# A change to a kernel

A Trainium2 kernel in raw Bass for eight cores. Each change is traced through the code before it is run; then its result is given, and at the end why.

## The inputs

From the reference program:

~~~python
kernel_name = 'mk_conv_preact_d1_conv_nchw128_cfd58e'
_drawn_inputs = setup_inputs
def setup_inputs(seed: int = 0):
    np.random.seed(seed)
    _w = jnp.asarray
    def _rec_inputs():
        import jax
        import jax.numpy as jnp
        _gk = jax.random.key(seed)
        x = -0.0003929 + 0.9999 * jax.random.normal(jax.random.fold_in(_gk, 1), (2, 128, 256, 256), jnp.float32)
        return x
    x = _rec_inputs()
    def _L0_conv_setup():
        import jax, jax.numpy as jnp
        import numpy as np
        BS = 4
        NH = 8
        DH = 32
        DIN = 128
        DOUT = 128
        H = 256
        W = 256
        B = 2
        key = jax.random.key(seed)
        k1, k2, k3 = jax.random.split(key, 3)
        x = jax.random.normal(k1, (B, DIN, H, W), jnp.float32)
        w_in = jax.random.normal(k2, (3 * NH * DH, DIN), jnp.float32) * 0.05
        b_in = jnp.full((3 * NH * DH,), 0.01, jnp.float32)
        w_out = jax.random.normal(k3, (DOUT, NH * DH), jnp.float32) * 0.05
        b_out = jnp.full((DOUT,), 0.01, jnp.float32)
        d = jnp.abs(jnp.arange(4 * BS, dtype=jnp.float32) - 2 * BS) ** 2.0
        vals = 1.0 / 16.0 * (d[:, None] + d[None, :]).reshape(-1)
        pce = jnp.tile(vals[None, :], (NH, 1)).astype(jnp.float32)
        return {'x': x, 'w_in': w_in, 'b_in': b_in, 'w_out': w_out, 'b_out': b_out, 'pce': pce}
    _L0_conv_all = _L0_conv_setup()
    _L0_conv_in = {k: v for k, v in _L0_conv_all.items() if k in ('w_in', 'b_in', 'w_out', 'b_out', 'pce', )}
    del _L0_conv_all
    return {
        "x": x,
        "L0_conv_w_in": _L0_conv_in["w_in"],
        "L0_conv_b_in": _L0_conv_in["b_in"],
        "L0_conv_w_out": _L0_conv_in["w_out"],
        "L0_conv_b_out": _L0_conv_in["b_out"],
        "L0_conv_pce": _L0_conv_in["pce"],
    }
def setup_inputs(seed=0):
    import zlib
    import numpy as np
    out = dict(_drawn_inputs(seed))
    spreads = {'L0_conv_b_in': (0.009999999776482582, 0.2), 'L0_conv_b_out': (0.009999999776482582, 0.2)}
    factors = {}
    for name, (base, spread) in spreads.items():
        noise = np.random.default_rng([zlib.crc32(name.encode()), seed]).standard_normal(out[name].shape)
        drawn = base * np.exp(spread * noise) if base else spread * noise
        out[name] = jnp.asarray(drawn.astype(out[name].dtype))
    for name, factor in factors.items():
        out[name] = (out[name] * factor).astype(out[name].dtype)
    return out
~~~

## The kernel

This version passes the check below. Parts that the changes do not touch are left out, as marked.

~~~python
from contextlib import ExitStack
import concourse.bass as bass
from concourse import mybir
from concourse.alu_op_type import AluOpType as ALU
BATCH, CH, HEIGHT, WIDTH = 2, 128, 256, 256
HEADS, HEAD_DIM, BLOCK = 8, 32, 4
GROUP_CH = 4
EPS = 1e-5
SCALE = HEAD_DIM ** -0.5
PARTS = 128
HG = 2
HPG = HEADS // HG
HD = HEADS * HEAD_DIM
QB = BLOCK * BLOCK
WIN = 3 * BLOCK
WIN_KEYS = WIN * WIN
GROUP_Q = HPG * QB
STRIP = 2 * BLOCK
KROWS = STRIP + 2 * BLOCK
SPAN = 4 * BLOCK
QUADS = WIDTH // SPAN
PAIRS = QUADS // 2
PAIR_TOKENS = 2 * STRIP * SPAN
PAIR_BLOCKS = 2 * SPAN // BLOCK
KCOLS = WIDTH + 2 * BLOCK
WB = WIN // BLOCK
KB = KROWS // BLOCK
KCB = KCOLS // BLOCK
TILE_CB = PARTS // (KB * QB)
TILES = KCB // TILE_CB
PIECE = 2 * SPAN
PIECES = WIDTH // PIECE
PIECE_TOKENS = PIECE * STRIP
PIECE_CB = PIECE // BLOCK
BAND_B = STRIP // BLOCK
CB_KEYS = BAND_B * QB
PLAIN_ROWS, BLOCKED_ROWS = 0, 1
BLOCKED = 1.0e30
BIG = 3.0e38
CORES = 8
CORES_PER_IMAGE = CORES // BATCH
OWN_ROWS = HEIGHT // CORES_PER_IMAGE
STRIPS = OWN_ROWS // STRIP
BANDS = STRIPS + 1
ALL_PIECES = BANDS * PIECES
ALL_QUADS = STRIPS * QUADS
STAT_ROWS = 4
STAT_BUFS = 8
STAT_LOADS = HEIGHT // STAT_ROWS
STAT_PIECE = 512
STAT_PIECES = STAT_ROWS * WIDTH // STAT_PIECE
STAT_PARTS = (0, 3 * STAT_LOADS // 4, STAT_LOADS)
PAIR_PLACES, QUAD_PLACES, TILES_OF_TWO = 12, 6, 3
WARM_UP, STAY_WARM = 40, 12
AHEAD = 3
EARLY = 2
def build(nc, x_image, x, x_own, w_in_t, b_in_c, w_out_t, b_out_c, pce, ident_d, group_avg_d, head_mask_d, edge_d, out):
    f32 = mybir.dt.float32
    f32r = mybir.dt.float32r
    ACT = mybir.ActivationFunctionType
    ctx = ExitStack()
    with ctx:
        def sb(name, shape, dtype=f32):
            return ctx.enter_context(nc.sbuf_tensor(name, shape, dtype))
        def pb(name):
            return ctx.enter_context(nc.psum_tensor(name, [PARTS, 512], f32))
        def sem(name):
            return ctx.enter_context(nc.semaphore(name))
        w_parts = sb("w_parts", [PARTS, 2, 3 * HD], f32r)
        w_out = sb("w_out", [PARTS, HG, CH])
        b_in = sb("b_in", [PARTS, 3 * HG])
        b_out = sb("b_out", [PARTS, 1])
        ident = sb("ident", [PARTS, PARTS])
        group_avg = sb("group_avg", [PARTS, 2, PARTS])
        head_mask = sb("head_mask", [PARTS, 2])
        edge_block = sb("edge_block", [PARTS, 2])
        zeros = sb("zeros", [PARTS, PARTS], mybir.dt.bfloat16)
        moments = sb("moments", [PARTS, 2, 2])
        var_eps = sb("var_eps", [PARTS, 1])
        minus_half = sb("minus_half", [PARTS, 1])
        norm = sb("norm", [PARTS, 3])
        b_all = sb("b_all", [PARTS, 3 * HG])
        bias_raw = sb("bias_raw", [PARTS, 2, WIN, WIN])
        bias_all = sb("bias_all", [PARTS, 2, 2, 3, WB, WB, QB])
        x_band = sb("x_band", [PARTS, 2, PIECES, PIECE_TOKENS])
        y_strip = sb("y_strip", [PARTS, 2, PAIRS, PAIR_TOKENS])
# ... lines 87 to 94 left out
            "p (b n) -> p b n", b=STAT_BUFS)
        q_diag = sb("q_diag", [PARTS, 2, HG, 2, 4, 2 * QB])
        stats = q_diag[:].rearrange("p j g r i q -> p (j g r i q)")[:, 0:STAT_LOADS * STAT_PIECES * 6].rearrange(
            "p (a s) -> p a s", s=6)
        probs = sb("probs", [PARTS, 2, 2, 2, 2 * WB, KB, QB])
        minus_max = sb("minus_max", [PARTS, 2, 8])
        row_sum = sb("row_sum", [PARTS, 2, 8])
        inv_sum = sb("inv_sum", [PARTS, 2, 8])
        pt_sb = sb("pt_sb", [PARTS, 2 * PAIR_PLACES, 2, HEADS, QB])
        o_left = sb("o_left_sb", [PARTS, HG * PAIR_TOKENS])
        o_sb = sb("o_sb", [PARTS, HG, PAIR_TOKENS])
        kq_bank, vy_bank = pb("kq_bank"), pb("vy_bank")
        o_bank = [pb("o_left"), pb("o_right")]
        s_bank = [pb("s_bank0"), pb("s_bank1")]
        t_bank, th_bank = pb("t_bank"), pb("th_bank")
        loaded_const, bias_in, bias_swapped = sem("loaded_const"), sem("bias_in"), sem("bias_swapped")
        stat_loaded = [sem(f"stat_loaded{n}") for n in range(STAT_BUFS)]
        stat_read = sem("stat_read")
        dve_step, pool_step, tables_ready = sem("dve_step"), sem("pool_step"), sem("tables_ready")
        avg_in, avg_out, var_ready, rstd_ready = sem("avg_in"), sem("avg_out"), sem("var_ready"), sem("rstd_ready")
        mean_ready, mean_seen, bias_ready = sem("mean_ready"), sem("mean_seen"), sem("bias_ready")
        out_bias_made, out_bias_ready = sem("out_bias_made"), sem("out_bias_ready")
        cleared_pool = sem("cleared_pool")
        x_loaded, y_loaded = [[sem(f"{name}{b}") for b in range(2)] for name in ("x_loaded", "y_loaded")]
        y_stored = sem("y_stored")
        xh_rounded, xh_split = sem("xh_rounded"), sem("xh_split")
        k_made, k_shifted, k_ready = sem("k_made"), sem("k_shifted"), sem("k_ready")
        q_made, q_biased, q_ready = sem("q_made"), sem("q_biased"), sem("q_ready")
        v_made, v_ready, v_shifted = sem("v_made"), sem("v_ready"), sem("v_shifted")
        v_placed = [sem("v_placed_even"), sem("v_placed_odd")]
        s_made, biased, exp_done, inverted, normed = (
            sem("s_made"), sem("biased"), sem("exp_done"), sem("inverted"), sem("normed"))
        t_made, pt_act, pt_dve = sem("t_made"), sem("pt_act"), sem("pt_dve")
        o_made, o_ready, o_added, y_made, y_ready = sem("o_made"), sem("o_ready"), sem("o_added"), sem("y_made"), sem("y_ready")
        N_CONST = 8
        N_BIAS = QB
        HALF_TILES = PIECE_CB // TILE_CB // 2
        V_MOVES = PIECE_CB // 2
        HALF = PARTS // TILE_CB
        def pt_place(J, pair):
            return J // 2 % 2 * PAIR_PLACES + J % 2 * QUAD_PLACES + TILES_OF_TWO * pair
        PAIR_TILES = 2 * SPAN // BLOCK // TILE_CB
        V_SHIFTS = TILE_CB
        START = 64
        def at(n):
            return n + START
        def piece_number(b, k):
            return 2 * k + b if b < 2 else b * PIECES + k
        def band_and_piece(n):
            return (n % 2, n // 2) if n < 2 * PIECES else divmod(n, PIECES)
        PIECE_AT = {J: AHEAD + J for J in range(QUADS)}
        PIECE_AT |= {QUADS + 2 + 2 * m: n for m, n in enumerate(range(AHEAD + QUADS, ALL_PIECES))}
        STEPS = ALL_QUADS + 3
        def pieces_made(J):
            return AHEAD + sum(at_J <= J for at_J in PIECE_AT)
        def outputs_made(J):
            return max(0, (J - 3) // 2)
        def piece_seen(G, col):
            return piece_number(G + 1, min(col // PIECE, PIECES - 1))
        def q_bank(n):
            return kq_bank if n >= AHEAD else o_bank[1]
        def slot(r, head):
            return head ^ 2 if r else head
        def window(par, i, r):
            return probs[:, par, i // 2, r, i % 2 * WB:(i % 2 + 1) * WB, r:r + WB, :].rearrange("p c b k -> p c (b k)")
        block = ctx.enter_context(nc.Block())
        @block.sync
        def _(sp):
            for produced in (*x_loaded, *y_loaded, y_stored, *v_placed, v_shifted):
                sp.sem_inc(produced, START)
            def load_band(b):
                if b >= 2:
                    sp.wait_ge(xh_split, at(piece_number(b - 2, PIECES - 1) + 1))
                sp.dma_start(x_band[:, b % 2], x[:, b]).then_inc(x_loaded[b % 2], 16)
            def load_y(G):
                sp.wait_ge(y_stored, at(16 * (G - 1)))
                sp.dma_start(y_strip[:, G % 2], x_own[:, G]).then_inc(y_loaded[G % 2], 16)
            def store_y(G, p0=0, p1=PAIRS):
                sp.wait_ge(y_ready, at(G * PAIRS + p1))
                sp.dma_start(out[:, G, p0:p1], y_strip[:, G % 2, p0:p1]).then_inc(y_stored, 16)
            def place_v(n):
                b, k = band_and_piece(n)
                sp.wait_ge(v_ready, at(n + 1))
                sp.wait_ge(v_placed[n % 2], at(16 * V_MOVES * (n // 2)))
                if b >= 2:
                    sp.wait_ge(v_shifted, at(16 * V_SHIFTS * ((b - 2) * PAIRS + min(k + 2, PAIRS))))
                row0 = 0 if b == 0 else CB_KEYS
                for cb in range(PIECE_CB // 2):
                    tile, to = divmod(1 + k * PIECE_CB + cb, TILE_CB)
                    to = to * KB * QB + row0
                    sp.dma_start(v_all[to:to + CB_KEYS, tile:tile + HALF_TILES + 1:HALF_TILES],
                                 v_stage[cb * CB_KEYS:(cb + 1) * CB_KEYS, n % 2]).then_inc(v_placed[n % 2], 16)
            def shift_v(P):
                first = P % PAIRS * PAIR_TILES
                tiles = slice(first, first + PAIR_TILES if P % PAIRS < PAIRS - 1 else TILES)
                sp.wait_ge(o_made, at(P + 1))
                sp.wait_ge(v_shifted, at(16 * V_SHIFTS * P))
                for cb in range(TILE_CB):
                    to = cb * KB * QB
                    sp.dma_start(v_all[to:to + CB_KEYS, tiles],
                                 v_all[to + CB_KEYS:to + 2 * CB_KEYS, tiles]).then_inc(v_shifted, 16)
            consts = ((w_in, w_in_t), (w_out[:], w_out_t), (b_in[:], b_in_c), (b_out[:], b_out_c),
                      (ident[:], ident_d), (group_avg[:], group_avg_d), (head_mask[:], head_mask_d), (edge_block[:], edge_d))
# ... lines 198 to 229 left out
        def _(pe):
# ... lines 231 to 239 left out
            pe.wait_ge(avg_in, 2)
            nc.tensor.matmul(o_bank[0][:, 0:2], group_avg[:, 1], moments[:, 1], start=False, stop=True).then_inc(avg_out, 1)
            for m in range(STAY_WARM):
                nc.tensor.transpose(t_bank[:, 0:PARTS], ident[:], ident[:])
            pe.wait_ge(mean_ready, 1)
            for c in range(3 * HG):
                mm = nc.tensor.matmul(th_bank[:, c:c + 1], w_in[:, c * PARTS:(c + 1) * PARTS], norm[:, 2:3], start=True, stop=True)
            mm.then_inc(mean_seen, 1)
            PRODUCTS = ((0, 0), (0, 1), (1, 0))
            def project(bank, n, c0):
                for m, (x_part, w_part) in enumerate(PRODUCTS):
                    mm = nc.tensor.matmul(bank, w_parts[:, w_part, c0:c0 + PARTS], xh_parts[:, n % 2, x_part],
                                          start=m == 0, stop=m == len(PRODUCTS) - 1)
                return mm
            def project_k(n):
                pe.wait_ge(xh_split, at(n + 1))
                pe.wait_ge(k_ready, at(n))
                pe.wait_ge(q_biased, at(n))
                for g in range(HG):
                    mm = project(kq_bank[:, g * PIECE_TOKENS:(g + 1) * PIECE_TOKENS], n, (HG + g) * PARTS)
                mm.then_inc(k_made, 1)
            def project_q(n):
                pe.wait_ge(k_ready if n >= AHEAD else q_biased, at(n + 1 if n >= AHEAD else n))
                for g in range(HG):
                    mm = project(q_bank(n)[:, g * PIECE_TOKENS:(g + 1) * PIECE_TOKENS], n, g * PARTS)
                mm.then_inc(q_made, 1)
            def project_v(n, outputs):
                pe.wait_ge(v_ready, at(n))
                pe.wait_ge(y_ready, at(outputs))
                for half in range(2):
                    for m, (x_part, w_part) in enumerate(PRODUCTS):
                        mm = nc.tensor.matmul(
                            vy_bank[:, half * HD:(half + 1) * HD],
                            xh_parts[:, n % 2, x_part, half * PARTS:(half + 1) * PARTS],
                            w_parts[:, w_part, 2 * HD:], start=m == 0, stop=m == len(PRODUCTS) - 1)
                mm.then_inc(v_made, 1)
            def scores(J, side):
                G, t = divmod(J, QUADS)
                if side == 0:
                    pe.wait_ge(q_ready, at(J + 1))
                    pe.wait_ge(k_ready, at(piece_seen(G, t * SPAN) + 1))
                else:
                    pe.wait_ge(k_ready, at(piece_seen(G, (t + 1) * SPAN) + 1))
                pe.wait_ge(biased, at(J * 8 + 4 * side))
                for i in (2 * side, 2 * side + 1):
                    cb = t * (SPAN // BLOCK) + i
                    to_key = WIN_KEYS * (i % 2)
                    for r in range(2):
                        for pair in range(HEADS // 2):
                            g, half = divmod(pair, 2)
                            rows = slice(half * HALF, (half + 1) * HALF)
                            to = 2 * QB * (pair ^ 1 if r else pair)
                            mm = nc.tensor.matmul(
                                s_bank[r][to:to + 2 * QB, to_key:to_key + WIN_KEYS],
                                q_diag[rows, J % 2, g, r, i],
                                k_all[rows, g, cb:cb + WB, r:r + WB, :].rearrange("p c b k -> p c (b k)"),
                                start=True, stop=True)
                mm.then_inc(s_made, 1)
            def transposes(J, pair):
                pe.wait_ge(normed, at(J * 8 + 4 * pair + 4))
                pe.wait_ge(pt_dve, at(J * 2 + pair))
                if pair == 0:
                    pe.wait_ge(out_bias_ready, 1)
                    pe.wait_ge(pt_act, at(J))
                for bank, place, cb in ((t_bank, 0, 0), (th_bank, pair, TILE_CB), (t_bank, 1, 2 * TILE_CB)):
                    keys_first = bank[:].rearrange("p (s r c) -> p s r c", s=2, r=2)
                    for r in range(2):
                        mm = nc.tensor.transpose(
                            keys_first[:, place, r],
                            probs[:, J % 2, pair, r, cb:cb + TILE_CB].rearrange("p c b k -> p (c b k)"), ident[:])
                mm.then_inc(t_made, 1)
            def weigh_v(J, g):
                G, t = divmod(J, QUADS)
                if g == 0:
                    pe.wait_ge(pt_act, at(J + 2))
                    pe.wait_ge(pt_dve, at(J * 2 + 4))
                    last = piece_seen(G, (t + 2) * SPAN)
                    for n in (last - 1, last):
                        pe.wait_ge(v_placed[n % 2], at(16 * V_MOVES * (n // 2 + 1)))
                    pe.wait_ge(o_added, at(J // 2))
                    for half in range(2):
                        rows = slice(half * HALF, (half + 1) * HALF)
                        for h in range(HPG):
                            o = o_bank[half][HEAD_DIM * h:HEAD_DIM * (h + 1), :].rearrange(
                                "p (m i q) -> p m i q", m=2 * HG, i=PAIR_BLOCKS)
                            nc.tensor.matmul(o[:, :, 1 + half:PAIR_BLOCKS:PAIR_BLOCKS // 2], zeros[rows, 0:HEAD_DIM], zeros[rows],
                                             start=True, stop=False)
                place0 = pt_place(J, 0)
                for m, tile in enumerate((2, 0, 4, 1, 3)):
                    for half in range(2):
                        rows = slice(half * HALF, (half + 1) * HALF)
                        i0, i1 = max(0, 2 * tile - 2 + half), min(PAIR_BLOCKS, 2 * tile + 1 + half)
                        place = place0 + TILES_OF_TWO * tile - 2 + half + i0 - (2 * tile - 2 + half)
                        for h in range(HPG):
                            head = g * HPG + h
                            step = HEADS + slot(1, head) - head
                            p = pt_sb[rows, place:place + i1 - i0].rearrange(
                                "p s r h q -> p s (r h) q")[:, :, head:head + step + 1:step]
                            o = o_bank[half][HEAD_DIM * h:HEAD_DIM * (h + 1), g * PAIR_TOKENS:(g + 1) * PAIR_TOKENS].rearrange(
                                "p (r i q) -> p i r q", r=2, i=PAIR_BLOCKS)
                            mm = nc.tensor.matmul(o[:, i0:i1], v_all[rows, 2 * t + tile, head * HEAD_DIM:(head + 1) * HEAD_DIM], p,
                                                  start=False, stop=g == HG - 1 and m == 4)
                if g == HG - 1:
                    mm.then_inc(o_made, 1)
            def project_out(J):
                pe.wait_ge(o_added, at(J // 2 + 1))
                pe.wait_ge(y_ready, at(J // 2))
                pe.wait_ge(v_ready, at(pieces_made(J + 4)))
                for g in range(HG):
                    mm = nc.tensor.matmul(vy_bank[:, 0:PAIR_TOKENS], w_out[:, g], o_sb[:, g], start=g == 0, stop=g == HG - 1)
                mm.then_inc(y_made, 1)
            def project_bias():
                pe.wait_ge(bias_ready, 1)
                for g in range(HG):
                    mm = nc.tensor.matmul(th_bank[:, 0:1], w_out[:, g], b_all[:, 2 * HG + g:2 * HG + g + 1],
                                          start=g == 0, stop=g == HG - 1)
                mm.then_inc(out_bias_made, 1)
            for n in range(AHEAD):
                if n == EARLY:
# ... lines 359 to 361 left out
                if n == 0:
                    project_bias()
                project_v(n, 0)
            for J in range(STEPS):
                for side in range(2):
                    if J + side < ALL_QUADS:
                        scores(J + side, 1 - side)
                    if 0 <= J - 1 < ALL_QUADS:
                        transposes(J - 1, side)
                    if J % 2 == 1 and 0 <= J - 3 < ALL_QUADS:
                        weigh_v(J - 3, side)
                    if side == 0 and J in PIECE_AT:
                        project_k(PIECE_AT[J])
                        project_v(PIECE_AT[J], outputs_made(J))
                    if side == 1 and J in PIECE_AT:
                        project_q(PIECE_AT[J])
                if J % 2 == 0 and J >= 4:
                    project_out(J - 4)
        @block.scalar
        def _(act):
            for q in range(QB):
                ww, hh = q // BLOCK, q % BLOCK
                src = bass.AP(pce.tensor, 16 * (BLOCK - ww) + (BLOCK - hh), [[256, HEADS], [16, WIN], [1, WIN]])
                act.dma_start(bias_raw[q::QB, 0], src).then_inc(bias_in, 16)
            act.wait_ge(bias_in, 16 * N_BIAS)
            for pair in range(HEADS // 2):
                to, src = pair * 2 * QB, (pair ^ 1) * 2 * QB
                act.dma_start(bias_raw[to:to + 2 * QB, 1], bias_raw[src:src + 2 * QB, 0]).then_inc(bias_swapped, 16)
            act.wait_ge(loaded_const, 16 * N_CONST)
            for produced in (k_ready, q_biased, exp_done, pt_act, o_ready):
                act.sem_inc(produced, START)
            def keep_k(n):
                b, k = band_and_piece(n)
                act.wait_ge(k_made, at(n + 1))
                if b >= 2:
                    act.wait_ge(k_shifted, at(n - 2 * PIECES + 1))
                row0 = 0 if b == 0 else BAND_B
                for g in range(HG):
                    ins = nc.scalar.activation(
                        k_all[:, g, 1 + k * PIECE_CB:1 + (k + 1) * PIECE_CB, row0:row0 + BAND_B, :].rearrange("p c b k -> p c (b k)"),
                        kq_bank[:, g * PIECE_TOKENS:(g + 1) * PIECE_TOKENS].rearrange("p (c k) -> p c k", k=CB_KEYS),
                        ACT.Identity, bias=b_all[:, HG + g:HG + g + 1])
                ins.then_inc(k_ready, 1)
            def bias_q(n):
                b, k = band_and_piece(n)
                act.wait_ge(q_made, at(n + 1))
                for g in range(HG):
                    ins = nc.scalar.activation(
                        q_all[:, b % 2, g, :, k * PIECE_CB:(k + 1) * PIECE_CB, :],
                        q_bank(n)[:, g * PIECE_TOKENS:(g + 1) * PIECE_TOKENS].rearrange("p (c b q) -> p b c q", b=BAND_B, q=QB),
                        ACT.Identity, bias=b_all[:, g:g + 1])
                ins.then_inc(q_biased, 1)
            def exps(J, i):
                for r in range(2):
                    n = 2 * i + r
                    act.wait_ge(biased, at(J * 8 + n + 1))
                    w = window(J % 2, i, r)
                    nc.scalar.activation(w, w, ACT.Exp, bias=minus_max[:, J % 2, n:n + 1], scale=-1.0,
                                         accum_out=row_sum[:, J % 2, n:n + 1]).then_inc(exp_done, 1)
            def keep_pt_halves(J):
                act.wait_ge(t_made, at(J * 2 + 2))
                first = pt_place(J, 0) + 1
                ins = nc.scalar.activation(
                    pt_sb[:, first:first + TILES_OF_TWO + 1:TILES_OF_TWO].rearrange("p s r h q -> p s (r h q)"),
                    th_bank[:].rearrange("p (s c) -> p s c", s=2), ACT.Copy)
                ins.then_inc(pt_act, 1)
            def keep_o(P):
                act.wait_ge(o_made, at(P + 1))
                act.wait_ge(o_added, at(P))
                nc.scalar.activation(o_left[:], o_bank[0][:], ACT.Copy).then_inc(o_ready, 1)
            nc.scalar.activation(row_sum[:, 0, 0:1], ident[:, 0:1], ACT.Exp)
            act.wait_ge(bias_ready, 1)
            for n in range(AHEAD):
                keep_k(n)
                bias_q(n)
            for J in range(STEPS):
                if J % 2 == 0 and J >= 4:
                    keep_o(J // 2 - 2)
                for i in range(4):
                    if J < ALL_QUADS:
                        exps(J, i)
                    if i == 3 and 0 <= J - 1 < ALL_QUADS:
                        keep_pt_halves(J - 1)
                    if i == 1 and J in PIECE_AT:
                        keep_k(PIECE_AT[J])
                if J in PIECE_AT:
                    bias_q(PIECE_AT[J])
        @block.gpsimd
        def _(pool):
            nc.gpsimd.memset(zeros[:], 0.0).then_inc(cleared_pool, 1)
            nc.gpsimd.memset(minus_half[:], -0.5).then_inc(cleared_pool, 1)
            nc.gpsimd.memset(v_all[:], 0.0).then_inc(cleared_pool, 1)
            pool.wait_ge(cleared_pool, 3)
            chain = [0]
            def then(ins):
                chain[0] += 1
                ins.then_inc(pool_step, 1)
                pool.wait_ge(pool_step, chain[0])
# ... lines 460 to 485 left out
            def spread_q(J):
                G, t = divmod(J, QUADS)
                pool.wait_ge(q_biased, at(piece_seen(G, t * SPAN) + 1))
                pool.wait_ge(s_made, at(2 * (J - 1)))
                for g in range(HG):
                    for r in range(2):
                        q = q_all[:, (G + r) % 2, g, 1 - r, 4 * t:4 * (t + 1), :]
                        ins = nc.gpsimd.tensor_tensor(
                            q_diag[:, J % 2, g, r].rearrange("p i (h q) -> p h i q", h=2),
                            q.unsqueeze(1).to_broadcast([PARTS, 2, 4, QB]),
                            head_mask[:].unsqueeze(2).unsqueeze(3).to_broadcast([PARTS, 2, 4, QB]), ALU.mult)
                ins.then_inc(q_ready, 1)
            def norms(J, i):
                pool.wait_ge(inverted, at(J * 4 + i + 1))
                for r in range(2):
                    n = 2 * i + r
                    w = window(J % 2, i, r)
                    nc.gpsimd.tensor_scalar(w, w, inv_sum[:, J % 2, n:n + 1], 1.0, ALU.mult, ALU.mult).then_inc(normed, 1)
            def shift_k(n):
                b, k = band_and_piece(n)
                pool.wait_ge(s_made, at(2 * ((b - 2) * QUADS + min(2 * k + 3, QUADS))))
                cols = k_all[:, :, 1 + k * PIECE_CB:1 + (k + 1) * PIECE_CB]
                pool.wait_ge(k_ready, at(piece_number(b - 1, k) + 1))
                for g in range(HG):
                    ins = nc.gpsimd.tensor_copy(cols[:, g, :, 0:BAND_B].rearrange("p c b k -> p c (b k)"),
                                                cols[:, g, :, BAND_B:].rearrange("p c b k -> p c (b k)"))
                ins.then_inc(k_shifted, 1)
# ... lines 513 to 522 left out
                norms(J, 2)
                norms(J, 3)
        @block.vector
        def _(dve):
            chain = [0]
            def then(ins):
                chain[0] += 1
                ins.then_inc(dve_step, 1)
                dve.wait_ge(dve_step, chain[0])
            for produced in (xh_rounded, xh_split, v_ready, biased, inverted, pt_dve, o_added, y_ready):
                dve.sem_inc(produced, START)
            nc.vector.memset(probs[:], 0.0)
            def channel_statistics(part):
                n0, n1 = STAT_PARTS[part:part + 2]
                for n in range(n0, n1):
                    buf_no = n % STAT_BUFS
                    dve.wait_ge(stat_loaded[buf_no], (n // STAT_BUFS + 1) * 16)
                    for k in range(STAT_PIECES):
                        ins = nc.vector.bn_stats(stats[:, n * STAT_PIECES + k, :],
                                                 stat_in[:, buf_no, k * STAT_PIECE:(k + 1) * STAT_PIECE])
                    ins.then_inc(stat_read, 1)
                dve.wait_ge(stat_read, n1)
                m = moments[:, part]
                then(nc.vector.bn_aggr(m, stats[:, n0 * STAT_PIECES:n1 * STAT_PIECES].rearrange("p a s -> p (a s)")))
                then(nc.vector.tensor_tensor(var_eps[:], m[:, 0:1], m[:, 0:1], ALU.mult))
                nc.vector.tensor_tensor(m[:, 1:2], m[:, 1:2], var_eps[:], ALU.add).then_inc(avg_in, 1)
            for part in range(2):
                channel_statistics(part)
            nc.vector.memset(k_all[:, :, 0].rearrange("p g b k -> p g (b k)"), 0.0)
            nc.vector.memset(k_all[:, :, KCB - 1].rearrange("p g b k -> p g (b k)"), 0.0)
            dve.wait_ge(avg_out, 1)
            avg = o_bank[0][:, 0:2]
            then(nc.vector.tensor_copy(norm[:, 0:1], avg[:, 0:1]))
            then(nc.vector.tensor_tensor(var_eps[:], norm[:, 0:1], norm[:, 0:1], ALU.mult))
            then(nc.vector.tensor_tensor(var_eps[:], avg[:, 1:2], var_eps[:], ALU.subtract))
            nc.vector.tensor_scalar(var_eps[:], var_eps[:], EPS, None, ALU.add).then_inc(var_ready, 1)
            dve.wait_ge(rstd_ready, 1)
            nc.vector.tensor_tensor(norm[:, 2:3], norm[:, 0:1], norm[:, 1:2], ALU.mult).then_inc(mean_ready, 1)
            def round_x(n):
                b, k = band_and_piece(n)
                dve.wait_ge(x_loaded[b % 2], at(16 * (b // 2 + 1)))
                dve.wait_ge(v_made, at(n - 1))
                dve.wait_ge(q_made, at(n - 1))
                nc.vector.tensor_scalar(xh_parts[:, n % 2, 0], x_band[:, b % 2, k], norm[:, 1:2], None,
                                        ALU.mult).then_inc(xh_rounded, 1)
            def split_x(n):
                b, k = band_and_piece(n)
                dve.wait_ge(xh_rounded, at(n + 1))
                nc.vector.scalar_tensor_tensor(out=xh_parts[:, n % 2, 1], in0=x_band[:, b % 2, k], scalar=norm[:, 1:2],
                                               in1=xh_parts[:, n % 2, 0], op0=ALU.mult, op1=ALU.subtract).then_inc(xh_split, 1)
            def keep_v(n):
                dve.wait_ge(v_made, at(n + 1))
                dve.wait_ge(v_placed[n % 2], at(16 * V_MOVES * (n // 2)))
                nc.vector.tensor_copy(v_stage[:, n % 2].rearrange("p s c -> p (s c)"), vy_bank[:]).then_inc(v_ready, 1)
            def add_bias(J, i):
                G, t = divmod(J, QUADS)
                if i % 2 == 0:
                    dve.wait_ge(t_made, at(J * 2 + i // 2 - 3))
                dve.wait_ge(s_made, at(J * 2 + i // 2 + 1))
                col = 0 if t == 0 and i == 0 else 2 if t == QUADS - 1 and i == 3 else 1
                for r in range(2):
                    n = 2 * i + r
                    at_edge = (G == 0 and r == 0) or (G == STRIPS - 1 and r == 1)
                    nc.vector.tensor_tensor_reduce(
                        out=window(J % 2, i, r),
                        in0=s_bank[r][:, WIN_KEYS * (i % 2):WIN_KEYS * (i % 2 + 1)].rearrange("p (c k) -> p c k", c=WB),
                        in1=bias_all[:, r, BLOCKED_ROWS if at_edge else PLAIN_ROWS, col].rearrange("p c b k -> p c (b k)"),
                        scale=1.0, scalar=BIG, op0=ALU.add, op1=ALU.min,
                        accum_out=minus_max[:, J % 2, n:n + 1]).then_inc(biased, 1)
            def invert(J, i):
                dve.wait_ge(exp_done, at(J * 8 + 2 * i + 2))
                nc.vector.reciprocal(inv_sum[:, J % 2, 2 * i:2 * i + 2],
                                     row_sum[:, J % 2, 2 * i:2 * i + 2]).then_inc(inverted, 1)
            def keep_pt(J, pair):
                dve.wait_ge(t_made, at(J * 2 + pair + 1))
                first = pt_place(J, pair)
                places = pt_sb[:, first:first + 3:2].rearrange("p s r h q -> p s (r h q)")
                nc.vector.tensor_copy(places, t_bank[:].rearrange("p (s c) -> p s c", s=2)).then_inc(pt_dve, 1)
            def add_o(P):
                dve.wait_ge(o_ready, at(P + 1))
                dve.wait_ge(y_made, at(P))
                nc.vector.tensor_tensor(o_sb[:].rearrange("p g n -> p (g n)"), o_left[:], o_bank[1][:], ALU.add).then_inc(o_added, 1)
            def residual(P):
                G, t = divmod(P, PAIRS)
                if t == 0:
                    dve.wait_ge(y_loaded[G % 2], at(16 * (G // 2 + 1)))
                dve.wait_ge(y_made, at(P + 1))
                y = y_strip[:, G % 2, t]
                nc.vector.scalar_tensor_tensor(out=y, in0=vy_bank[:, 0:PAIR_TOKENS], scalar=b_out[:], in1=y,
                                               op0=ALU.add, op1=ALU.add).then_inc(y_ready, 1)
            dve.wait_ge(tables_ready, 1)
            for n in range(AHEAD + 1):
                round_x(n)
                split_x(n)
                if n == 0:
                    dve.wait_ge(mean_seen, 1)
                    nc.vector.tensor_tensor(b_all[:], b_in[:], th_bank[:, 0:3 * HG], ALU.subtract).then_inc(bias_ready, 1)
                if n == 1:
                    dve.wait_ge(out_bias_made, 1)
                    nc.vector.tensor_tensor(b_out[:], b_out[:], th_bank[:, 0:1], ALU.add).then_inc(out_bias_ready, 1)
                if n > 0:
                    keep_v(n - 1)
                if n == EARLY:
                    add_bias(0, 0)
                    add_bias(0, 1)
            for J in range(STEPS):
                live = J < ALL_QUADS
                if 0 <= J - 1 < ALL_QUADS:
                    invert(J - 1, 2)
                    invert(J - 1, 3)
                if J % 2 == 1 and J >= 5:
                    residual((J - 5) // 2)
                if live:
                    add_bias(J, 2)
                    add_bias(J, 3)
                if J % 2 == 0 and J >= 4:
                    add_o(J // 2 - 2)
                if 0 <= J - 1 < ALL_QUADS:
                    keep_pt(J - 1, 0)
                if live:
                    invert(J, 0)
                    invert(J, 1)
                if J in PIECE_AT:
                    keep_v(PIECE_AT[J])
                if J + 1 < ALL_QUADS:
                    add_bias(J + 1, 0)
                    add_bias(J + 1, 1)
                if 0 <= J - 1 < ALL_QUADS:
                    keep_pt(J - 1, 1)
                if J + 1 in PIECE_AT:
                    round_x(PIECE_AT[J + 1])
                    split_x(PIECE_AT[J + 1])
            residual(ALL_QUADS // 2 - 1)
def kernel(x, L0_conv_w_in, L0_conv_b_in, L0_conv_w_out, L0_conv_b_out, L0_conv_pce):
    import numpy as np
    import concourse.bacc as bacc
    from concourse.bass_utils import run_bass_kernel_spmd
    x, w_in, b_in, w_out, b_out, pce = (
        np.asarray(a) for a in (x, L0_conv_w_in, L0_conv_b_in, L0_conv_w_out, L0_conv_b_out, L0_conv_pce))
# ... lines 662 to 676 left out
    def in_bands(rows):
        blocks = rows.reshape(CH, BANDS, BAND_B, BLOCK, PIECES, PIECE_CB, BLOCK)
        return np.ascontiguousarray(blocks.transpose(0, 1, 4, 5, 2, 6, 3)).reshape(CH, BANDS, PIECES, PIECE_TOKENS)
    def in_pairs(rows):
        blocks = rows.reshape(CH, STRIPS, 2, BLOCK, PAIRS, PAIR_BLOCKS, BLOCK)
        return np.ascontiguousarray(blocks.transpose(0, 1, 4, 2, 5, 6, 3)).reshape(CH, STRIPS, PAIRS, PAIR_TOKENS)
    def in_rows(pairs):
        blocks = pairs.reshape(CH, STRIPS, PAIRS, 2, PAIR_BLOCKS, BLOCK, BLOCK)
        return blocks.transpose(0, 1, 3, 6, 2, 4, 5).reshape(CH, OWN_ROWS, WIDTH)
    arrays = []
    for core in range(CORES):
        b, part = divmod(core, CORES_PER_IMAGE)
        edges = [BLOCKED if part == 0 else 0.0, BLOCKED if part == CORES_PER_IMAGE - 1 else 0.0]
        arrays.append(shared | {
# ... lines 691 to 694 left out
            "edge_d": np.tile(np.array(edges, np.float32), (PARTS, 1)),
        })
    nc = bacc.Bacc("TRN2", target_bir_lowering=False, num_devices=CORES)
    aps = {n: nc.dram_tensor(n, a.shape, mybir.dt.float32, kind="ExternalInput").ap() for n, a in arrays[0].items()}
    out = nc.dram_tensor("out_d", (CH, STRIPS, PAIRS, PAIR_TOKENS), mybir.dt.float32, kind="ExternalOutput").ap()
# ... lines 700 to 705 left out
~~~

## The check

Each version is built for the chip and then run in the instruction-level simulator with its race detector on. The run must end, and the outputs must be finite and agree with the reference within bounds. A version can fail by a data race, a semaphore race, a deadlock, NaN or inf, wrong values, a read of memory that it has not written, or a refusal by the build. The simulator fills memory that was never written with NaN and refuses most reads of bytes that still belong to an earlier tile.

## Change 1, to the kernel above

~~~diff
--- before.py
+++ after.py
@@ -74,7 +74,7 @@
         group_avg = sb("group_avg", [PARTS, 2, PARTS])
         head_mask = sb("head_mask", [PARTS, 2])
         edge_block = sb("edge_block", [PARTS, 2])
-        zeros = sb("zeros", [PARTS, PARTS], mybir.dt.bfloat16)
+        zeros = sb("zeros", [PARTS, PARTS // 2], mybir.dt.bfloat16)
         moments = sb("moments", [PARTS, 2, 2])
         var_eps = sb("var_eps", [PARTS, 1])
         minus_half = sb("minus_half", [PARTS, 1])
@@ -101,10 +101,9 @@
         row_sum = sb("row_sum", [PARTS, 2, 8])
         inv_sum = sb("inv_sum", [PARTS, 2, 8])
         pt_sb = sb("pt_sb", [PARTS, 2 * PAIR_PLACES, 2, HEADS, QB])
-        o_left = sb("o_left_sb", [PARTS, HG * PAIR_TOKENS])
         o_sb = sb("o_sb", [PARTS, HG, PAIR_TOKENS])
         kq_bank, vy_bank = pb("kq_bank"), pb("vy_bank")
-        o_bank = [pb("o_left"), pb("o_right")]
+        o_bank = [pb("o_bank0"), pb("o_bank1")]
         s_bank = [pb("s_bank0"), pb("s_bank1")]
         t_bank, th_bank = pb("t_bank"), pb("th_bank")
         loaded_const, bias_in, bias_swapped = sem("loaded_const"), sem("bias_in"), sem("bias_swapped")
@@ -125,7 +124,7 @@
         s_made, biased, exp_done, inverted, normed = (
             sem("s_made"), sem("biased"), sem("exp_done"), sem("inverted"), sem("normed"))
         t_made, pt_act, pt_dve = sem("t_made"), sem("pt_act"), sem("pt_dve")
-        o_made, o_ready, o_added, y_made, y_ready = sem("o_made"), sem("o_ready"), sem("o_added"), sem("y_made"), sem("y_ready")
+        o_started, o_made, o_act, o_dve, y_made, y_ready = sem("o_started"), sem("o_made"), sem("o_act"), sem("o_dve"), sem("y_made"), sem("y_ready")
         N_CONST = 8
         N_BIAS = QB
         HALF_TILES = PIECE_CB // TILE_CB // 2
@@ -144,7 +143,13 @@
             return (n % 2, n // 2) if n < 2 * PIECES else divmod(n, PIECES)
         PIECE_AT = {J: AHEAD + J for J in range(QUADS)}
         PIECE_AT |= {QUADS + 2 + 2 * m: n for m, n in enumerate(range(AHEAD + QUADS, ALL_PIECES))}
-        STEPS = ALL_QUADS + 3
+        STEPS = ALL_QUADS + 4
+        EVEN = QUADS + 2
+        K_AT = {(J, 0): n for J, n in PIECE_AT.items()}
+        V_AT = {(J, 1): n for J, n in PIECE_AT.items()}
+        Q_AT = {(J, 1) if J < EVEN else (J + 1, 0): n for J, n in PIECE_AT.items()}
+        OUT_AT = {(J, 0 if J < EVEN else 1): J - 5 for J in range(5, STEPS, 2)}
+        WEIGH_AT = {(J0 + 3 + part // 2, part % 2): (J0, part) for J0 in range(0, ALL_QUADS, 2) for part in range(4)}
         def pieces_made(J):
             return AHEAD + sum(at_J <= J for at_J in PIECE_AT)
         def outputs_made(J):
@@ -308,41 +313,49 @@
                             keys_first[:, place, r],
                             probs[:, J % 2, pair, r, cb:cb + TILE_CB].rearrange("p c b k -> p (c b k)"), ident[:])
                 mm.then_inc(t_made, 1)
-            def weigh_v(J, g):
+            def weigh_v(J, part):
                 G, t = divmod(J, QUADS)
-                if g == 0:
+                swapped, tiles = part // 2, ((2, 0, 4), (1, 3))[part % 2]
+                if part == 0:
                     pe.wait_ge(pt_act, at(J + 2))
                     pe.wait_ge(pt_dve, at(J * 2 + 4))
                     last = piece_seen(G, (t + 2) * SPAN)
                     for n in (last - 1, last):
                         pe.wait_ge(v_placed[n % 2], at(16 * V_MOVES * (n // 2 + 1)))
-                    pe.wait_ge(o_added, at(J // 2))
+                    pe.wait_ge(o_act, at(J // 2))
+                    pe.wait_ge(o_dve, at(J // 2))
                     for half in range(2):
                         rows = slice(half * HALF, (half + 1) * HALF)
                         for h in range(HPG):
-                            o = o_bank[half][HEAD_DIM * h:HEAD_DIM * (h + 1), :].rearrange(
-                                "p (m i q) -> p m i q", m=2 * HG, i=PAIR_BLOCKS)
+                            o = o_bank[half][HEAD_DIM * h:HEAD_DIM * (h + 1), 0:PAIR_TOKENS].rearrange(
+                                "p (r i q) -> p r i q", r=2, i=PAIR_BLOCKS)
                             nc.tensor.matmul(o[:, :, 1 + half:PAIR_BLOCKS:PAIR_BLOCKS // 2], zeros[rows, 0:HEAD_DIM], zeros[rows],
                                              start=True, stop=False)
-                place0 = pt_place(J, 0)
-                for m, tile in enumerate((2, 0, 4, 1, 3)):
+                if part == 2:
+                    pe.wait_ge(o_started, J // 2 + 1)
+                for tile in tiles:
                     for half in range(2):
+                        g = half ^ swapped
                         rows = slice(half * HALF, (half + 1) * HALF)
-                        i0, i1 = max(0, 2 * tile - 2 + half), min(PAIR_BLOCKS, 2 * tile + 1 + half)
-                        place = place0 + TILES_OF_TWO * tile - 2 + half + i0 - (2 * tile - 2 + half)
+                        first = 2 * tile - 2 + half
+                        i0, i1 = max(0, first), min(PAIR_BLOCKS, first + 3)
+                        place = pt_place(J, 0) + TILES_OF_TWO * tile - 2 + half + i0 - first
                         for h in range(HPG):
                             head = g * HPG + h
                             step = HEADS + slot(1, head) - head
                             p = pt_sb[rows, place:place + i1 - i0].rearrange(
                                 "p s r h q -> p s (r h) q")[:, :, head:head + step + 1:step]
-                            o = o_bank[half][HEAD_DIM * h:HEAD_DIM * (h + 1), g * PAIR_TOKENS:(g + 1) * PAIR_TOKENS].rearrange(
+                            o = o_bank[g][HEAD_DIM * h:HEAD_DIM * (h + 1), 0:PAIR_TOKENS].rearrange(
                                 "p (r i q) -> p i r q", r=2, i=PAIR_BLOCKS)
                             mm = nc.tensor.matmul(o[:, i0:i1], v_all[rows, 2 * t + tile, head * HEAD_DIM:(head + 1) * HEAD_DIM], p,
-                                                  start=False, stop=g == HG - 1 and m == 4)
-                if g == HG - 1:
+                                                  start=False, stop=part == 3 and tile == tiles[-1])
+                if part == 1:
+                    mm.then_inc(o_started, 1)
+                if part == 3:
                     mm.then_inc(o_made, 1)
             def project_out(J):
-                pe.wait_ge(o_added, at(J // 2 + 1))
+                pe.wait_ge(o_act, at(J // 2 + 1))
+                pe.wait_ge(o_dve, at(J // 2 + 1))
                 pe.wait_ge(y_ready, at(J // 2))
                 pe.wait_ge(v_ready, at(pieces_made(J + 4)))
                 for g in range(HG):
@@ -368,15 +381,16 @@
                         scores(J + side, 1 - side)
                     if 0 <= J - 1 < ALL_QUADS:
                         transposes(J - 1, side)
-                    if J % 2 == 1 and 0 <= J - 3 < ALL_QUADS:
-                        weigh_v(J - 3, side)
-                    if side == 0 and J in PIECE_AT:
-                        project_k(PIECE_AT[J])
-                        project_v(PIECE_AT[J], outputs_made(J))
-                    if side == 1 and J in PIECE_AT:
-                        project_q(PIECE_AT[J])
-                if J % 2 == 0 and J >= 4:
-                    project_out(J - 4)
+                    if (J, side) in OUT_AT:
+                        project_out(OUT_AT[J, side])
+                    if (J, side) in K_AT:
+                        project_k(K_AT[J, side])
+                    if (J, side) in V_AT:
+                        project_v(V_AT[J, side], outputs_made(J))
+                    if (J, side) in Q_AT:
+                        project_q(Q_AT[J, side])
+                    if (J, side) in WEIGH_AT:
+                        weigh_v(*WEIGH_AT[J, side])
         @block.scalar
         def _(act):
             for q in range(QB):
@@ -388,7 +402,7 @@
                 to, src = pair * 2 * QB, (pair ^ 1) * 2 * QB
                 act.dma_start(bias_raw[to:to + 2 * QB, 1], bias_raw[src:src + 2 * QB, 0]).then_inc(bias_swapped, 16)
             act.wait_ge(loaded_const, 16 * N_CONST)
-            for produced in (k_ready, q_biased, exp_done, pt_act, o_ready):
+            for produced in (k_ready, q_biased, exp_done, pt_act, o_act):
                 act.sem_inc(produced, START)
             def keep_k(n):
                 b, k = band_and_piece(n)
@@ -427,25 +441,27 @@
                 ins.then_inc(pt_act, 1)
             def keep_o(P):
                 act.wait_ge(o_made, at(P + 1))
-                act.wait_ge(o_added, at(P))
-                nc.scalar.activation(o_left[:], o_bank[0][:], ACT.Copy).then_inc(o_ready, 1)
+                act.wait_ge(y_made, at(P))
+                nc.scalar.activation(o_sb[:, 0], o_bank[0][:, 0:PAIR_TOKENS], ACT.Copy).then_inc(o_act, 1)
             nc.scalar.activation(row_sum[:, 0, 0:1], ident[:, 0:1], ACT.Exp)
             act.wait_ge(bias_ready, 1)
             for n in range(AHEAD):
                 keep_k(n)
                 bias_q(n)
             for J in range(STEPS):
-                if J % 2 == 0 and J >= 4:
-                    keep_o(J // 2 - 2)
+                if J % 2 == 1 and J >= 5:
+                    keep_o((J - 5) // 2)
                 for i in range(4):
                     if J < ALL_QUADS:
                         exps(J, i)
                     if i == 3 and 0 <= J - 1 < ALL_QUADS:
                         keep_pt_halves(J - 1)
-                    if i == 1 and J in PIECE_AT:
-                        keep_k(PIECE_AT[J])
-                if J in PIECE_AT:
-                    bias_q(PIECE_AT[J])
+                    if i == 1 and (J, 0) in K_AT:
+                        keep_k(K_AT[J, 0])
+                    if i == 1 and (J, 0) in Q_AT:
+                        bias_q(Q_AT[J, 0])
+                if (J, 1) in Q_AT:
+                    bias_q(Q_AT[J, 1])
         @block.gpsimd
         def _(pool):
             nc.gpsimd.memset(zeros[:], 0.0).then_inc(cleared_pool, 1)
@@ -529,7 +545,7 @@
                 chain[0] += 1
                 ins.then_inc(dve_step, 1)
                 dve.wait_ge(dve_step, chain[0])
-            for produced in (xh_rounded, xh_split, v_ready, biased, inverted, pt_dve, o_added, y_ready):
+            for produced in (xh_rounded, xh_split, v_ready, biased, inverted, pt_dve, o_dve, y_ready):
                 dve.sem_inc(produced, START)
             nc.vector.memset(probs[:], 0.0)
             def channel_statistics(part):
@@ -598,10 +614,10 @@
                 first = pt_place(J, pair)
                 places = pt_sb[:, first:first + 3:2].rearrange("p s r h q -> p s (r h q)")
                 nc.vector.tensor_copy(places, t_bank[:].rearrange("p (s c) -> p s c", s=2)).then_inc(pt_dve, 1)
-            def add_o(P):
-                dve.wait_ge(o_ready, at(P + 1))
+            def keep_o(P):
+                dve.wait_ge(o_made, at(P + 1))
                 dve.wait_ge(y_made, at(P))
-                nc.vector.tensor_tensor(o_sb[:].rearrange("p g n -> p (g n)"), o_left[:], o_bank[1][:], ALU.add).then_inc(o_added, 1)
+                nc.vector.tensor_copy(o_sb[:, 1], o_bank[1][:, 0:PAIR_TOKENS]).then_inc(o_dve, 1)
             def residual(P):
                 G, t = divmod(P, PAIRS)
                 if t == 0:
@@ -630,25 +646,27 @@
                 if 0 <= J - 1 < ALL_QUADS:
                     invert(J - 1, 2)
                     invert(J - 1, 3)
-                if J % 2 == 1 and J >= 5:
-                    residual((J - 5) // 2)
+                if J % 2 == 0 and J > EVEN:
+                    residual((J - 6) // 2)
                 if live:
                     add_bias(J, 2)
                     add_bias(J, 3)
-                if J % 2 == 0 and J >= 4:
-                    add_o(J // 2 - 2)
+                if J % 2 == 1 and J >= 5:
+                    keep_o((J - 5) // 2)
                 if 0 <= J - 1 < ALL_QUADS:
                     keep_pt(J - 1, 0)
+                if J % 2 == 1 and 5 <= J < EVEN:
+                    residual((J - 5) // 2)
                 if live:
                     invert(J, 0)
                     invert(J, 1)
-                if J in PIECE_AT:
-                    keep_v(PIECE_AT[J])
                 if J + 1 < ALL_QUADS:
                     add_bias(J + 1, 0)
                     add_bias(J + 1, 1)
                 if 0 <= J - 1 < ALL_QUADS:
                     keep_pt(J - 1, 1)
+                if J in PIECE_AT:
+                    keep_v(PIECE_AT[J])
                 if J + 1 in PIECE_AT:
                     round_x(PIECE_AT[J + 1])
                     split_x(PIECE_AT[J + 1])
~~~

### Trace

1. Hunks in order.
- `zeros` shrinks to [128, 64] bf16.
- `o_left` (SBUF) is deleted; the o banks are renamed.
- `o_ready`, `o_added` become `o_started`, `o_act`, `o_dve`.
- `STEPS` grows by one; `EVEN`, `K_AT`, `V_AT`, `Q_AT`, `OUT_AT`, `WEIGH_AT` appear.
- `weigh_v` runs in four parts, with bank chosen by head group `g`, columns 0:256.
- `project_out` waits on `o_act` and `o_dve`.
- The PE loop is rescheduled from the tables.
- ACT: `keep_o` copies bank 0 to `o_sb[:, 0]`; keep_k and bias_q follow the tables.
- DVE: `add_o` becomes `keep_o` (bank 1 to `o_sb[:, 1]`); `residual` and `keep_v` move.

2. Numbers. ALL_QUADS = 128, STEPS = 132, QUADS = 16, PIECES = 8, ALL_PIECES = 72, PAIR_TOKENS = 256, PAIR_BLOCKS = 8. `PIECE_AT` gives n = 3..18 at J = 0..15, then 19..71 at J = 18, 20, ..., 122. EVEN = 18. `OUT_AT` holds odd J 5..131, arguments 0..126: 64 pairs. `WEIGH_AT` puts pair J0 at (J0+3, 0), (J0+3, 1), (J0+4, 0), (J0+4, 1), with no key repeated; its last is (130, 1). DVE residuals: odd J 5..17 give 0..6, even J 20..130 give 7..62, and the final call gives 63. Both `keep_o` give 0..63 for odd 5..131. No count is missed.

3. Zero matmul shape. `o[:, :, 1 + half:PAIR_BLOCKS:PAIR_BLOCKS // 2]` is [32, 2, 2, 16] = 64 columns; `zeros[rows]` is now 64 wide. They match. Lines 231 to 239, the PE's opening, are left out; whether they read `zeros` at its old width is not visible.

4. Are the has_written bits right in each bank? The PSUM page of the Trainium skill says a start matmul clears the bits of the whole bank on its quadrant, and later ones overwrite where a bit is clear. Each of the four h covers its own 32-partition quadrant. Bank 0 (half 0 first): zeros on i = 1, 5; tile 2 writes 2..4, tile 0 writes 0, tile 4 writes 6..7. All eight i are then set, and tiles 1 (0..2) and 3 (4..6) add. Bank 1 (half 1 first): zeros on 2, 6; tiles 2, 0, 4 write 3..5, 0..1, 7; the rest add. Parts 2 and 3 then add onto fully written columns. No second start occurs, so nothing is lost.

5. Is the sum the same? Part 0/1 does g = half, part 2/3 does g = half ^ 1, so each g receives both key halves, all five tiles. Old `add_o` summed two banks; now each bank is already the sum, and `o_sb[:, g]` gets bank g. `head = g * HPG + h` selects matching v columns, probabilities and output rows. Equal in value.

6. Row tiles in one bank: bank 1 is written by rows 64..127 in parts 0 and 1, then by rows 0..63 in part 2. The skill's PSUM page warns that different row tiles must not hit one bank together. Part 1's last matmul carries `mm.then_inc(o_started, 1)`, and part 2 begins with `pe.wait_ge(o_started, J // 2 + 1)`: J = 0 waits 1, J = 126 waits 64. The semaphore is not raised by START and the wait has no `at`, consistently. The TensorE page has matmuls complete in program order, so that increment covers all of parts 0 and 1. Between pairs, part 0 waits for `o_act` and `o_dve` at J // 2, which follow `o_made`.

7. Stop flags: part 3, tile 3, both halves and all h, hence both banks and all quadrants, before `o_made`. Readers wait `o_made` at P + 1. ACT reads bank 0 and DVE bank 1, so they do not share a bank.

8. `o_sb` reuse: both `keep_o(P)` wait `y_made` at P, raised by the last matmul of the previous `project_out`; the reader waits both semaphores at P + 1. Writers go to disjoint halves. Closed in both directions.

9. `pt_sb` now lives longer: pair J0 is read until (J0+4, 1), and quad J0+4 reuses the same places (J // 2 % 2 repeats). `keep_pt(J0+4, 0)` runs in DVE step J0+5, after `keep_o(J0/2)`, which waited `o_made`. ACT's `keep_pt_halves(J0+4)` likewise follows its own `keep_o` at the top of step J0+5. The overwrite is ordered behind part 3.

10. `v_all`: `shift_v(P)` waits `o_made`, one step later than before, and moves tiles 4P..4P+3; pair P+1 starts at tile 4P+4. Place of a late piece n needs at most the shift of pair J0 = 2n-30, whose part 3 is at step 2n-26; the piece is projected at 2n-20 and first weighed at 2n-15 or later. The slack stays positive. The order of the sync calls is in the left-out lines 198 to 229.

11. `vy_bank` sharing. Step 5: project_out(0) at side 0 waits `v_ready` at pieces_made(4) = 8, kept in DVE step 4. project_v(8) at side 1 waits `y_ready` at outputs_made(5) = 1; residual(0) comes in DVE step 5 before keep_v. Step 19: project_out(14) at side 1 waits y_ready 7 (residual 6, step 17) and v_ready 20 (piece 19, step 18). Step 20: project_v(20) waits outputs_made = 8, and residual(7) opens DVE step 20. Step 18: outputs 7, outs 5..17 are seven. Every count covers the outputs issued before it.

12. Can the reordered waits form a cycle? Step 5: PE (5, 0) needs biased 44 and pt_dve 8, both from DVE step 4, then o_act and o_dve 1. ACT keep_o is first in step 5; DVE keep_o needs only s_made from scores(5, 1), issued before project_out. residual(0) follows keep_pt(4, 0), whose transposes precede project_out on the PE. Step 19: add_bias(20, 0) and keep_pt(18, 1) need scores(20, 0) and transposes(18, 1), issued before the out. keep_v late in step 20 needs project_v at (20, 1), which needs only earlier DVE work. Step 131: keep_o(63) needs part 3 from (130, 1), then the out and final residual. No edge points backwards.

13. `kq_bank` and `xh_parts`. For J >= 18, q(n) moves to (J+1, 0) and waits `k_ready` at n+1 from ACT step J; ACT bias_q comes after exps(J+1, 1), which need only DVE step J. project_k(20) waits q_biased 20, bias_q(19) in ACT step 19. round_x(n) still waits v_made and q_made at n-1, so buffer n % 2 is free; round_x(21) in DVE step 21 needs q(19), made at (19, 0). q of piece n is biased in step 2n-19, and quad 2n-16 first needs it; the pool loop is partly left out.

14. Leftovers: printed uses of `o_left`, `o_ready` and `o_added` are all replaced. `o_act` and `o_dve` get START on their own producers. The new copies read PSUM with ACT and DVE and write SBUF, which is legal.

15. Weighing: no fault appears in the printed lines. The riskiest access is the cross-half write into the other bank in part 2, closed by `pe.wait_ge(o_started, J // 2 + 1)`; next is the longer `pt_sb` life, closed by `keep_o` standing before `keep_pt`. The remaining doubt is the hidden PE opening and sync order. The forecast is a pass.

Verdict before the run: it passes the check (chance of passing: 86 in 100).

### Result

The version passed the check. It also gave the right result on a Trainium2 chip.

## Why change 1 passed

A near version failed with a data race:

~~~text
PsumBankConflict: PSUM bank conflict (core 0): PE WRITE(o_bank1) and the earlier PE WRITE(o_bank1) both use PSUM bank 3, partitions 0-31, and nothing orders them: the earlier instruction is PE instruction #413 and engine PE is only synchronized with PE instructions through #400. PSUM collision: two Tensor Engine matmuls from different row tiles (stationary operands at SBUF partitions 64 and 0, tiling mode 64x32) write the same PSUM bank quadrant (partitions 0-31 and 0-31) without ordering. The PE array runs different row tiles of one tiling mode concurrently; on trn2 this is NRT error 1004 (PSUM_COLLISION) at 4 or more fp32 columns per matmul and silently wrong sums at 1-2 columns.
[cut]
~~~

From that version to this one:

~~~diff
--- before.py
+++ after.py
@@ -125,5 +125,5 @@
             sem("s_made"), sem("biased"), sem("exp_done"), sem("inverted"), sem("normed"))
         t_made, pt_act, pt_dve = sem("t_made"), sem("pt_act"), sem("pt_dve")
-        o_made, o_act, o_dve, y_made, y_ready = sem("o_made"), sem("o_act"), sem("o_dve"), sem("y_made"), sem("y_ready")
+        o_started, o_made, o_act, o_dve, y_made, y_ready = sem("o_started"), sem("o_made"), sem("o_act"), sem("o_dve"), sem("y_made"), sem("y_ready")
         N_CONST = 8
         N_BIAS = QB
@@ -332,4 +332,6 @@
                             nc.tensor.matmul(o[:, :, 1 + half:PAIR_BLOCKS:PAIR_BLOCKS // 2], zeros[rows, 0:HEAD_DIM], zeros[rows],
                                              start=True, stop=False)
+                if part == 2:
+                    pe.wait_ge(o_started, J // 2 + 1)
                 for tile in tiles:
                     for half in range(2):
@@ -348,4 +350,6 @@
                             mm = nc.tensor.matmul(o[:, i0:i1], v_all[rows, 2 * t + tile, head * HEAD_DIM:(head + 1) * HEAD_DIM], p,
                                                   start=False, stop=part == 3 and tile == tiles[-1])
+                if part == 1:
+                    mm.then_inc(o_started, 1)
                 if part == 3:
                     mm.then_inc(o_made, 1)
~~~

The change picks the output bank by head group, `o = o_bank[g]`, with `g = half ^ swapped`. The key half, and so the row tile at partitions 0 or 64, changes inside one bank: `o_bank[1]` takes rows 64 to 127 in parts 0 and 1, then rows 0 to 63 in parts 2 and 3. `o_bank[0]` takes them the other way round.

The PSUM page states the deciding rule: different row tiles may not write one bank at the same time, and software must synchronise them. Issue order on the PE is not enough, since the array runs row tiles concurrently.

What holds is `mm.then_inc(o_started, 1)` on part 1's last matmul and `pe.wait_ge(o_started, J // 2 + 1)` before part 2. By the TensorE page matmuls complete in program order, so that one increment covers all of parts 0 and 1.

The near version differs only by this semaphore. Its message names two PE writes to `o_bank1`, stationary operands at partitions 64 and 0, with nothing ordering them: the step from part 1 to part 2. Before the change, `o_bank[half]` tied each bank to one row tile, so no such wait was needed. From one pair to the next, `o_act` and `o_dve` order the swap back.

The trace in hindsight. Step 6 decided it: it cites the row-tile rule, finds the swap of rows in bank 1 and closes it with `o_started`, recounting the waits as 1 to 64.

Step 10 is false in "moves tiles 4P..4P+3": `first = P % PAIRS * PAIR_TILES` starts again each strip, and at the last pair of a strip the slice runs to `TILES`, so pair 7 moves tiles 28 to 32 (`TILES` is 33). Likewise "pair P+1 starts at tile 4P+4" holds only for P from 0 to 6, in the first strip; from pair 7 to 8 the start is tile 0. The order it wanted still comes from the waits. Two smaller slips do not change the forecast: in step 11 `residual(7)` does not open DVE step 20, since `invert(19, 2)` and `invert(19, 3)` come first, and in step 12 the DVE's `keep_o` does not need only `s_made`, since it waits for `o_made` and `y_made` itself and `s_made` is a wait of the `add_bias` calls before it.

Steps 3, 10 and 13 left hidden lines open: the PE opening, the sync calls and the pool loop. The pass settles these for the simulator, and the right result was also obtained on the chip.

To carry over. When a change makes matmuls from different row tiles of one tiling mode write the same PSUM bank quadrant, check at each switch of row tile for an explicit drain or a semaphore wait on a count that is reached only after the last matmul of the earlier tile; PE issue order alone does not keep them apart.
